# A change to a kernel

A Trainium2 kernel in raw Bass. Each change is traced through the code before it is run; then its result is given, and at the end why.

## The inputs

From the reference program:

~~~python
kernel_name = 'mk_flamingo_gated_d4_seqx_r8_96be85'
~~~

The reference program's inputs, by name, type and shape:

~~~text
x: float32 [4, 256, 256]
ctx_1024: float32 [4, 256, 128]
g_xattn: float32 [4]
g_ffn: float32 [4]
L0_xattn_Wq: float32 [128, 128]
L0_xattn_bq: float32 [128]
L0_xattn_Wk: float32 [128, 128]
L0_xattn_bk: float32 [128]
L0_ffn_gate_w: float32 [64, 256]
L0_ffn_w_gate: float32 [64, 256, 128]
L0_ffn_w_up: float32 [64, 256, 128]
L0_ffn_w_down: float32 [64, 128, 256]
L1_xattn_in_proj_w: float32 [256, 128]
L1_xattn_conv_w: float32 [256, 4]
L1_xattn_conv_b: float32 [256]
L1_xattn_x_proj_w: float32 [40, 256]
L1_xattn_dt_proj_w: float32 [256, 8]
L1_xattn_dt_proj_b: float32 [256]
L1_xattn_A_log: float32 [256, 16]
L1_xattn_D: float32 [256]
L1_ffn_A: float32 [64, 16, 256]
L1_ffn_B: float32 [64, 256, 16]
L1_ffn_W: float32 [256, 256]
L1_ffn_bias: float32 [256]
L2_xattn_Wq: float32 [256, 2048]
L2_xattn_Wk: float32 [128, 2048]
L2_xattn_Wv: float32 [128, 2048]
L2_xattn_Wo: float32 [2048, 256]
L2_xattn_gq: float32 [128]
L2_xattn_gk: float32 [128]
L2_ffn_Wr: float32 [8, 256]
L2_ffn_Wg: float32 [8, 176, 256]
L2_ffn_Wu: float32 [8, 176, 256]
L2_ffn_Wd: float32 [8, 256, 176]
L2_ffn_Wsg: float32 [352, 256]
L2_ffn_Wsu: float32 [352, 256]
L2_ffn_Wsd: float32 [256, 352]
L3_xattn_in_proj_w: float32 [256, 128]
L3_xattn_conv_w: float32 [256, 1, 4]
L3_xattn_conv_b: float32 [256]
L3_xattn_x_proj_w: float32 [40, 256]
L3_xattn_dt_proj_w: float32 [256, 8]
L3_xattn_dt_proj_b: float32 [256]
L3_xattn_A_log: float32 [256, 16]
L3_xattn_D: float32 [256]
L3_ffn_gate_w: float32 [32, 256]
L3_ffn_Wg: float32 [32, 256, 96]
L3_ffn_Wu: float32 [32, 256, 96]
L3_ffn_Wd: float32 [32, 96, 256]
L3_ffn_cWg: float32 [16, 256, 128]
L3_ffn_cWu: float32 [16, 256, 128]
L3_ffn_cWd: float32 [16, 128, 256]
~~~

## The kernel

This version passes the check below. Parts that the changes do not touch are left out, as marked.

~~~python
from contextlib import ExitStack
import concourse.bass as bass
from concourse import mybir
F32 = mybir.dt.float32
BF16 = mybir.dt.bfloat16
I32 = mybir.dt.int32
U32 = mybir.dt.uint32
ALU = mybir.AluOpType
ACT = mybir.ActivationFunctionType
AX_X = mybir.AxisListType.X
ds = bass.ds
P = 128
B, S, D = 4, 256, 256
C = 128
T = B * S
NT = T // P
HD = D // P
TPB = S // P
HALF = 512
# ... lines 20 to 24 left out
class Link:
    def __init__(self, eng, sem):
        self.eng, self.sem, self.base, self.i, self.per, self.n = eng, sem, 0, None, 0, 0
# ... lines 28 to 33 left out
    def __call__(self, ins):
        ins.then_inc(self.sem, 1)
        if self.i is None:
            self.base += 1
            self.eng.wait_ge(self.sem, self.base)
        else:
            self.n += 1
            self.eng.wait_ge(self.sem, self.i * self.per + (self.base + self.n))
def flamingo_kernel(nc, A, out):
    with ExitStack() as ctx:
        def sb(name, shape, dt=F32):
            return ctx.enter_context(nc.sbuf_tensor(name, shape, dt))
# ... lines 46 to 48 left out
        bank = [ctx.enter_context(nc.psum_tensor(f"bank{i}", [P, HALF], F32)) for i in range(8)]
# ... lines 50 to 57 left out
        rstd = sb("rstd", [P, NT])
# ... lines 59 to 62 left out
        def area(at, *shape):
            n = 1
            for k in shape:
                n *= k
            assert at + n <= ARENA, (at, n)
            v = arena[:, at:at + n]
            if len(shape) == 2:
                v = v.rearrange("p (a b) -> p a b", a=shape[0])
            elif len(shape) == 3:
                v = v.rearrange("p (a b c) -> p a b c", a=shape[0], b=shape[1])
            return v
# ... lines 74 to 80 left out
        gwT = sb("gwT", [P, HD, 64])
# ... lines 82 to 97 left out
        def prep_sp(sp):
# ... lines 99 to 105 left out
            sp.dma_start(gates[:, 0, :], A["g_xattn"].rearrange("(a n) -> a n", a=1).to_broadcast([P, LAYERS])).then_inc(s_ld_g, 16)
            sp.dma_start(gates[:, 1, :], A["g_ffn"].rearrange("(a n) -> a n", a=1).to_broadcast([P, LAYERS])).then_inc(s_ld_g, 16)
            ssm_loads_sp(sp)
        def prep_pool(pool):
            link = pool_link
            link(nc.gpsimd.memset(ident[:, :], 0.0))
            nc.gpsimd.affine_select(out=ident[:, :], in_=ident[:, :], compare_op=ALU.not_equal, fill=1.0, base=0,
                                    pattern=[[-1, P]], channel_multiplier=1).then_inc(s_const, 1)
            nc.gpsimd.memset(minus_half[:, :], -0.5).then_inc(s_const, 1)
        def prep_pe(pe, first, last_group):
            if first == 0:
                pe.wait_ge(s_const, 2)
            for n in range(first, last_group):
                blocks, dst = prep_groups[n]
# ... lines 120 to 125 left out
                if n == 4:
                    pe.wait_ge(s_center[0], 2)
                    pe.wait_ge(s_ld_ssm, 16 * 18)
                    pe.wait_ge(s_yT, NT // 2)
# ... lines 130 to 137 left out
        def prep_act(act, first, last_group):
            for n in range(first, last_group):
                blocks, dst = prep_groups[n]
                act.wait_ge(s_prep_t, n + 1)
                nc.scalar.copy(dst, bank[n % 2][0:dst.shape[0], 0:dst.shape[1]]).then_inc(s_prep, 1)
# ... lines 143 to 149 left out
        s_yT = sem("s_yT")
# ... lines 151 to 162 left out
        def norm_dve(dve, k):
            for j in range(NT // 2):
                dve.wait_ge(s_rstd, NT // 2 * k + j + 1)
                for i in (2 * j, 2 * j + 1):
                    nc.vector.tensor_scalar(y[:, i, :], x[:, i, :], moments[:, i, 0:1], rstd[:, i:i + 1],
                                            ALU.subtract, ALU.mult).then_inc(s_y, 1)
# ... lines 169 to 173 left out
        def norm_pe(pe, k, t, use=None):
            for j in range(NT // 2):
                pe.wait_ge(s_y, NT * k + 2 * j + 2)
                m = t * NT // 2 + j
                if m >= 2:
                    pe.wait_ge(s_yT, m - 1)
                for h in range(HD):
                    for i in range(2):
                        last = nc.tensor.transpose(bank[m % 2][:, (2 * h + i) * P:(2 * h + i + 1) * P],
                                                   y[:, 2 * j + i, h * P:(h + 1) * P], ident[:, :])
                last.then_inc(s_yT_t, 1)
                if use and j:
                    pe.wait_ge(s_yT, m)
                    use(j - 1)
            if use:
                pe.wait_ge(s_yT, (t + 1) * NT // 2)
                use(NT // 2 - 1)
        def centered_dve(dve, rows):
# ... lines 192 to 194 left out
            nc.vector.tensor_scalar(rows, rows, moments[0:n, 0, 0:1], None, ALU.subtract).then_inc(s_center[0], 1)
        def rows_turn_pe(pe, b, t, banks):
            m = t * NT // 2 + b
            if m >= 2:
                pe.wait_ge(s_yT, m - 1)
            for h in range(HD):
                for i in range(2):
                    last = nc.tensor.transpose(bank[banks[b % 2]][:, (2 * h + i) * P:(2 * h + i + 1) * P],
                                               x[:, 2 * b + i, h * P:(h + 1) * P], ident[:, :])
            last.then_inc(s_yT_t, 1)
        def rows_turn_act(act, b, t, banks):
            act.wait_ge(s_yT_t, t * NT // 2 + b + 1)
            nc.scalar.copy(yT[:, :, 2 * b * P:(2 * b + 2) * P],
                           bank[banks[b % 2]][:, :].rearrange("p (h n) -> p h n", h=HD)).then_inc(s_yT, 1)
        def pair_logits(to, width, weights):
            def use(j):
                for i in (2 * j, 2 * j + 1):
                    for h in range(HD):
                        use.last = nc.tensor.matmul(to[:, i * width:(i + 1) * width], yT[:, h, i * P:(i + 1) * P],
                                                    weights[:, h, :], start=(h == 0), stop=(h == HD - 1))
            return use
        def norm_act(act, t):
            for j in range(NT // 2):
                m = t * NT // 2 + j
                act.wait_ge(s_yT_t, m + 1)
                nc.scalar.copy(yT[:, :, 2 * j * P:(2 * j + 2) * P],
                               bank[m % 2][:, :].rearrange("p (h n) -> p h n", h=HD)).then_inc(s_yT, 1)
        SSM = ("L1_xattn_", "L3_xattn_")
        DI, DS, DR, DC = 256, 16, 8, 4
        HC = DI // P
        NB = 4
        GB = DS // NB
# ... lines 227 to 272 left out
        s_ssm_B = [sem(f"s_ssm_B{r}") for r in range(2)]
        s_ssm_C = [sem(f"s_ssm_C{r}") for r in range(2)]
# ... lines 275 to 295 left out
        def ssm_loads_sp(sp):
            for m, name in enumerate(SSM):
# ... lines 298 to 307 left out
                for dst, src in loads:
                    sp.dma_start(dst, src).then_inc(s_ld_ssm, 16)
            sp.dma_start(g_wr[:, :], A["L2_ffn_Wr"]).then_inc(s_ld_ssm, 16)
            sp.dma_start(e_gw[:, :], A["L3_ffn_gate_w"]).then_inc(s_ld_ssm, 16)
        def ssm_A_act(act):
            act.wait_ge(s_ld_ssm, 16 * 18)
            flat = ssm_A[:, :, :, :].rearrange("p m c n -> p (m c n)")
            act_link(nc.scalar.activation(flat, flat, ACT.Exp))
            nc.scalar.mul(flat, flat, -1.0).then_inc(s_A, 1)
# ... lines 317 to 337 left out
        def ssm_u_act(act, m):
            for c in range(HC):
                act.wait_ge(s_sp_v, HC * m + c + 1)
                nc.scalar.activation(ssm_u[:, c, :], ssm_v[:, c, :], ACT.Silu).then_inc(s_sp_u, 1)
# ... lines 342 to 347 left out
        def ssm_conv_dve(dve, m, c, taps):
            dve.wait_ge(s_sp_pad, 4 * m + 2 * c + 2)
            v = ssm_v[:, c, :].rearrange("p (b l) -> p b l", b=B)
            for k in taps:
                tap = ssm_pad[:, B * c:B * (c + 1), k:k + S]
                if k == 0:
                    dve_link(nc.vector.tensor_scalar(v, tap, conv_w[:, m, c, 0:1], ssm_par[:, 0, m, c:c + 1],
                                                     ALU.mult, ALU.add))
                else:
                    last = nc.vector.scalar_tensor_tensor(out=v, in0=tap, scalar=conv_w[:, m, c, k:k + 1], in1=v,
                                                          op0=ALU.mult, op1=ALU.add)
                    if k < DC - 1:
                        dve_link(last)
                    else:
                        last.then_inc(s_sp_v, 1)
# ... lines 363 to 380 left out
        def ssm_dt_act(act, m, c):
            nc.scalar.activation(ssm_y[:, m, :, c, :], ssm_u[:, c, :].rearrange("p (b l) -> p b l", b=B), ACT.Copy,
                                 scale=ssm_par[:, 2, m, c:c + 1])
            for h in range(2):
                cols = slice(h * HALF, (h + 1) * HALF)
                act.wait_ge(s_sp_dtp, 4 * m + 2 * c + h + 1)
                bias = ssm_par[:, 1, m, c:c + 1]
# ... lines 388 to 390 left out
                nc.scalar.activation(ssm_delta[:, c, cols], ssm_e[:, c, cols], ACT.Copy, bias=2.0).then_inc(s_sp_e, 1)
# ... lines 392 to 450 left out
        def ssm_row_sp(sp, m, b, g, k):
            dst, sems = ((ssm_B, s_ssm_B), (ssm_C, s_ssm_C))[k]
            src = bc_rows[m][ds(b, 1), k * DS + g * NB:k * DS + (g + 1) * NB, :].rearrange("a n l -> a (n l)")
            sp.dma_start(dst[:, g % 2, :], src.to_broadcast([P, NB * S])).then_inc(sems[g % 2], 16)
# ... lines 455 to 467 left out
        def ssm_in_product(dve, m, b, j):
# ... lines 469 to 471 left out
            dve.wait_ge(s_ssm_B[g % 2], turns * 16 + 16)
# ... lines 473 to 493 left out
        def ssm_hC(eng, ops, m, b, j):
# ... lines 495 to 498 left out
            eng.wait_ge(s_ssm_C[g % 2], turns * 16 + 16)
            if not (isinstance(b, int) and b == 0 and j < 2):
                eng.wait_ge((s_ssm_sum, s_ssm_red)[m], b * GB * HC + (j - 1))
# ... lines 502 to 531 left out
        def ssm_out_dve(dve, m, b):
            for c in range(HC):
                dve.wait_ge(s_ssm_red, b * GB * HC + (GB - 1) * HC + c + 1)
                row = ssm_y[:, m, ds(b, 1), c, :].rearrange("p a l -> p (a l)")
                nc.vector.tensor_tensor(row, row, ssm_acc[:, c, :], ALU.add).then_inc(s_ssm_red_y, 1)
        def ssm_sum_dve(dve, m, b):
            dve.wait_ge(s_ssm_sum, m * GROUPS + (b + 1) * GB * HC)
# ... lines 539 to 545 left out
        s_z_x = sem("s_z_x")
# ... lines 547 to 551 left out
        def gated_dve(dve, m, k):
# ... lines 553 to 558 left out
            for b in range(B + 1):
# ... lines 560 to 563 left out
                if b:
                    dve.wait_ge(s_z_t, m * B + b)
                    rows = x[:, TPB * (b - 1):TPB * b, :].rearrange("p a n -> p (a n)")
                    nc.vector.scalar_tensor_tensor(out=rows, in0=bank[b % 2][:, :], scalar=tanh_g[:, 0, 2 * m + 1:2 * m + 2],
                                                   in1=rows, op0=ALU.mult, op1=ALU.add).then_inc(s_z_x, 1)
                    norm_stats(dve, range(TPB * (b - 1), TPB * b), s_z_x, m * B + b)
        def gated_pe(pe, m, turned=None):
            for b in range(B):
                pe.wait_ge(s_z_prod, m * B + b + 1)
                if b >= 2:
                    pe.wait_ge(s_z_x, m * B + b - 1)
# ... lines 575 to 581 left out
        att_q = area(0, T)
        att_k = area(T, T)
        att_e = area(2 * T, 2, TPB, S)
        att_T = area(2 * T + 2 * TPB * S, 2, TPB, S)
# ... lines 586 to 597 left out
        s_l0_x = sem("s_l0_x")
        def l0x_pe(pe):
# ... lines 600 to 605 left out
            l0x_pe_energy(pe, 0)
            l0x_pe_energy(pe, 1)
            norm_pe(pe, 0, 0)
# ... lines 609 to 635 stand in the diff
                pe.wait_ge(s_l0_exp, TPB * (b - 1))
            for i in range(TPB):
                last = nc.tensor.matmul(energy[:, i * S:(i + 1) * S],
# ... lines 639 to 641 left out
        def l0x_pe_out(pe, b):
# ... lines 643 to 652 left out
            pe.wait_ge(s_yT, NT // 2)
            if b >= 2:
                pe.wait_ge(s_l0_x, b - 1)
# ... lines 656 to 661 left out
        def l0x_act(act):
            for w in range(2):
                for h in range(2):
                    act.wait_ge(s_l0_qkp, 2 * w + h + 1)
                    dst = (att_q, att_k)[w][:, h * HALF:(h + 1) * HALF]
                    nc.scalar.activation(dst, bank[2 + 2 * w + h][:, :], ACT.Identity,
                                         bias=bqk[:, w:w + 1]).then_inc(s_l0_qk, 1)
            norm_act(act, 0)
            for b in range(B):
# ... lines 671 to 673 left out
                for i in range(TPB):
                    nc.scalar.activation(att_e[:, b % 2, i, :], bank[2 + b % 2][:, i * S:(i + 1) * S], ACT.Exp,
                                         bias=att_top[:, b % 2, i:i + 1],
                                         accum_out=att_sum[:, b % 2, i:i + 1]).then_inc(s_l0_exp, 1)
                if b == 0:
                    prep_act(act, 4, len(prep_groups))
# ... lines 680 to 690 stand in the diff
                act.wait_ge(s_l0_out, b - 1)
            nc.scalar.copy(att_T[:, b % 2, :, :].rearrange("p a b -> p (a b)"), bank[4 + b % 2][:, :]).then_inc(s_l0_attT, 1)
        def l0x_dve(dve):
# ... lines 694 to 702 left out
            for b in range(B):
                dve.wait_ge(s_l0_energy, b + 1)
                if b >= 2:
# ... lines 706 to 718 stand in the diff
        def l0x_dve_add(dve, b):
            dve.wait_ge(s_l0_out, b + 1)
# ... lines 721 to 723 left out
            nc.vector.scalar_tensor_tensor(out=rows, in0=bank[b % 2][:, :], scalar=tanh_g[:, 0, 0:1], in1=rows,
                                           op0=ALU.mult, op1=ALU.add).then_inc(s_l0_x, 1)
            norm_stats(dve, range(TPB * b, TPB * (b + 1)), s_l0_x, b + 1)
        E0, K0, CAP, F0 = 64, 8, 128, 128
        PAIRS = E0 // 2
        RING, WRING, TURN = 4, 8, 8
# ... lines 730 to 736 stand in the diff
        f0_eq = area(at, K0, E0); at += K0 * E0
        F0_W = at
# ... lines 739 to 749 left out
        f0_more = area(F0_W, SUMS - 1, NT * D)
# ... lines 751 to 753 left out
        r_oc = arena[:, r_at:r_at + 2 * K0 * CAP].rearrange("p (r k c) -> p r k c", r=2, k=K0)
        r_eq = arena[:, r_at + 2 * K0 * CAP:r_at + 2 * K0 * (CAP + E0)].rearrange("p (r k e) -> p r k e", r=2, k=K0)
        f0_mask = sb("f0_mask", [P, NT, E0], BF16)
        tri = sb("tri", [P, P], BF16)
        ones_b = sb("ones_b", [P, P], BF16)
        iota_e = sb("iota_e", [P, E0])
        iota_c = sb("iota_c", [P, CAP])
        token_1 = sb("token_1", [P, NT])
        slots = sb("slots", [P, E0], I32)
        f0_top = sb("f0_top", [P, NT])
        f0_sum = sb("f0_sum", [P, NT])
        f0_w = sb("f0_w", [P, NT, K0])
        slot_w = sb("slot_w", [P, E0])
        put = sb("put", [P, E0], I32)
        slot_none = sb("slot_none", [P, E0])
        none_row = sb("none_row", [P, 1])
# ... lines 770 to 773 left out
        s_f0_logit = sem("s_f0_logit")
        s_f0_top = sem("s_f0_top")
# ... lines 776 to 799 left out
        s_f0_sum = [sem(f"s_f0_sum{a}") for a in range(SUMS)]
        def f0_added(eng, m):
            eng.wait_ge(s_f0_sum[m % SUMS], 16 * (m // SUMS + 1))
# ... lines 803 to 809 stand in the diff
        todo = [w for c in range(HC) for w in f0_work[c]] + [("group", q // TURN, q % TURN) for q in range(GROUPS)]
        cost = [(6.5, 6.9, 3.7)[w[2]] if w[0] == "dt" else 4.75 for w in todo]
# ... lines 812 to 820 left out
        def f0_const_pool(pool):
            nc.gpsimd.memset(f0_zero, 0.0).then_inc(s_f0_zero, 1)
            nc.gpsimd.iota(none_row[:, :], [[1, 1]], base=T + 1, channel_multiplier=1, allow_small_or_imprecise_dtypes=True)
            pool_link(nc.gpsimd.memset(tri[:, :], 1.0))
            nc.gpsimd.affine_select(out=tri[:, :], in_=tri[:, :], compare_op=ALU.is_gt, fill=0.0, base=0,
                                    pattern=[[1, P]], channel_multiplier=-1)
# ... lines 827 to 832 stand in the diff
            def load(n):
                for m, name in enumerate(("L0_ffn_w_gate", "L0_ffn_w_up", "L0_ffn_w_down")):
# ... lines 835 to 838 left out
                    sp.dma_start(f0_weight(m, n), src[:, ds(2 * n, 2), :]).then_inc(s_f0_w[n % WRING], 16)
            return load
# ... lines 841 to 849 stand in the diff
                load(n)
            sp.wait_ge(s_l0_x, B)
            sp.dma_start(f0_sums[0][0:T, :].rearrange("(i p) d -> p i d", p=P), x[:, :, :]).then_inc(s_f0_init, 16)
# ... lines 853 to 857 left out
            sp.dma_start(l1_bias[:, :], A["L1_ffn_bias"].rearrange("(a n) -> a n", a=1).to_broadcast([P, D])).then_inc(s_l1_ld, 16)
            sp.wait_ge(s_f0_init, 16)
            sp.wait_ge(s_f0_yrows, 16)
            sp.wait_ge(s_f0_logit, 1)
# ... lines 862 to 868 left out
            for n in range(PAIRS):
# ... lines 870 to 883 left out
                for b, j in f0_groups[n]:
                    g = b * GB + j // HC + 2
                    if j % HC == HC - 1 and g < B * GB:
                        ssm_load_sp(sp, 0, g // GB, g % GB)
            for m in range(E0 - SUMS, E0):
                f0_added(sp, m)
            sp.wait_ge(s_f0_d, PAIRS)
            for b in range(B):
                tiles = slice(TPB * b, TPB * (b + 1))
                for a, rows in enumerate(f0_sums[0:2]):
                    dst = x if a == 0 else f0_more[:, a - 1, :].rearrange("p (i d) -> p i d", d=D)
                    sp.dma_start(dst[:, tiles, :], rows[0:T, :].rearrange("(i p) d -> p i d", p=P)[:, tiles, :]
                                 ).then_inc(s_f0_more[b], 16)
        def f0_pool(pool):
            pool.wait_ge(s_f0_slots, 1)
            pool.wait_ge(s_f0_yrows, 16)
            def gather(n):
                if n >= RING:
                    pool.wait_ge(s_f0_T, n - RING + 1)
                for e in range(2):
                    nc.gpsimd.indirect_dma_start(
                        out=f0_xg[:, n % RING, e, :], out_offset=None, in_=y_rows,
                        in_offset=bass.IndirectOffsetOnAxis(ap=slots[:, 2 * n + e:2 * n + e + 1], axis=0),
                        oob_is_err=True).then_inc(s_f0_xg[n % RING], 16)
            def scatter(n):
                pool.wait_ge(s_f0_ye, n + 1)
                if n == 0:
                    pool.wait_ge(s_f0_clear, 16 * CLEARS)
                    pool.wait_ge(s_f0_init, 16)
                for e in range(2):
                    m = 2 * n + e
                    if m >= SUMS:
                        f0_added(pool, m - SUMS)
                    nc.gpsimd.indirect_dma_start(
                        out=f0_sums[m % SUMS], out_offset=bass.IndirectOffsetOnAxis(ap=put[:, m:m + 1], axis=0),
                        in_=f0_ye[:, n % RING, e * D:(e + 1) * D], in_offset=None, oob_is_err=True, compute_op=ALU.add).then_inc(s_f0_sum[m % SUMS], 16)
            LATE = RING + 2
            for n in range(PAIRS + LATE):
                if n < PAIRS:
                    gather(n)
# ... lines 924 to 929 stand in the diff
            for i in range(NT):
                for j in range(i + 1):
                    last = nc.tensor.matmul(bank[3][:, i * E0:(i + 1) * E0], tri[:, :] if j == i else ones_b[:, :],
                                            f0_mask[:, j, :], start=(j == 0), stop=(j == i))
            last.then_inc(s_f0_rank, 1)
            for i in range(NT):
                pe.wait_ge(s_f0_rhs, i + 1)
                pe.wait_ge(s_f0_oc, i + 1)
                for k in range(K0):
                    last = nc.tensor.matmul(bank[2][:, 0:2 * E0], r_oc[:, i % 2, k, :], r_rhs[:, i % 2, k, :],
# ... lines 940 to 983 left out
                        ssm_pe(pe, 0, b, j)
            down(*args(PAIRS - 1))
# ... lines 986 to 998 stand in the diff
            for i in range(NT):
                act.wait_ge(s_f0_eq, i + 1)
                if i >= 2:
                    act.wait_ge(s_f0_place, i - 1)
                nc.scalar.activation(r_rhs[:, i % 2, :, 0:E0], r_eq[:, i % 2, :, :], ACT.Copy, scale=token_1[:, i:i + 1])
                for k in range(K0):
                    last = nc.scalar.activation(r_rhs[:, i % 2, k, E0:2 * E0], r_eq[:, i % 2, k, :], ACT.Copy,
                                                scale=f0_w[:, i, k:k + 1])
# ... lines 1007 to 1012 left out
            def silu(n, r, m):
# ... lines 1014 to 1016 left out
                nc.scalar.activation(f0_sg[:, m, :], bank[2 + m][:, 0:2 * P], ACT.Tanh,
                                     scale=0.5).then_inc(s_f0_sg, 1)
            def evict(n, r, m):
# ... lines 1020 to 1023 left out
                for e in range(2):
                    last = nc.scalar.activation(f0_ye[:, r, e * D:(e + 1) * D], bank[4 + m][:, e * D:(e + 1) * D], ACT.Copy,
                                                scale=slot_w[:, 2 * n + e:2 * n + e + 1])
                last.then_inc(s_f0_ye, 1)
            act.wait_ge(s_f0_clear, 16 * CLEARS)
# ... lines 1029 to 1039 left out
        def f0_more_act(act):
            for m in range(E0 - SUMS, E0):
                f0_added(act, m)
            for b in range(B):
                tiles = slice(TPB * b, TPB * (b + 1))
                more = f0_more[:, SUMS - 2, :].rearrange("p (i d) -> p i d", d=D)
                rows = f0_sums[SUMS - 1][0:T, :].rearrange("(i p) d -> p i d", p=P)
                nc.scalar.dma_start(more[:, tiles, :], rows[:, tiles, :]).then_inc(s_f0_more[b], 16)
# ... lines 1048 to 1058 stand in the diff
                                             f0_sum[:, :].unsqueeze(2).to_broadcast([P, NT, E0]), ALU.mult))
            for i in range(NT):
                last = nc.vector.max(f0_w[:, i, :], f0_prob[:, i, :])
# ... lines 1062 to 1072 left out
            dve.wait_ge(s_f0_clear, 16 * CLEARS)
            for i in range(NT):
                if i >= 2:
                    dve.wait_ge(s_f0_rhs, i - 1)
                nc.vector.tensor_tensor(r_eq[:, i % 2, :, :], iota_e[:, :].unsqueeze(1).to_broadcast([P, K0, E0]),
                                        f0_if[:, i, :].unsqueeze(2).to_broadcast([P, K0, E0]),
                                        ALU.is_equal).then_inc(s_f0_eq, 1)
                dve.wait_ge(s_f0_eq, i + 1)
                dve_link(nc.vector.tensor_tensor(
                    prod, r_eq[:, i % 2, :, :], bank[3][:, i * E0:(i + 1) * E0].unsqueeze(1).to_broadcast([P, K0, E0]),
                    ALU.mult))
                dve_link(nc.vector.tensor_reduce(f0_pos[:, i, :], prod, AX_X, ALU.add))
                if i >= 2:
                    dve.wait_ge(s_f0_place, i - 1)
                nc.vector.tensor_tensor(r_oc[:, i % 2, :, :], iota_c[:, :].unsqueeze(1).to_broadcast([P, K0, CAP]),
                                        f0_pos[:, i, :].unsqueeze(2).to_broadcast([P, K0, CAP]),
                                        ALU.is_equal).then_inc(s_f0_oc, 1)
            dve.wait_ge(s_f0_place, NT)
            dve_link(nc.vector.tensor_scalar(slots[:, :], bank[2][:, 0:E0], 1.0, 0.0, ALU.subtract, ALU.max))
            dve.sem_inc(s_f0_slots, 1)
            dve.wait_ge(s_f0_const, 1)
            dve_link(nc.vector.tensor_scalar(slot_none[:, :], bank[2][:, 0:E0], 0.0, none_row[:, 0:1], ALU.is_equal, ALU.mult))
            nc.vector.scalar_tensor_tensor(out=put[:, :], in0=bank[2][:, 0:E0], scalar=-1.0, in1=slot_none[:, :],
                                           op0=ALU.add, op1=ALU.add)
            dve_link(nc.vector.tensor_scalar(slot_w[:, :], bank[2][:, E0:2 * E0], tanh_g[:, 1, 0:1], None, ALU.mult))
# ... lines 1098 to 1120 left out
            for b in range(B):
                dve.wait_ge(s_f0_more[b], 16 * SUMS)
                rows = x[:, TPB * b:TPB * (b + 1), :].rearrange("p a n -> p (a n)")
                more = f0_more[:, :, TPB * b * D:TPB * (b + 1) * D]
                dve_link(nc.vector.tensor_tensor(rows, rows, more[:, 0, :], ALU.add))
                nc.vector.tensor_tensor(rows, rows, more[:, 1, :], ALU.add).then_inc(s_f0_x, 1)
# ... lines 1127 to 1173 left out
        def turn_pe(pe, groups, banks, written, copied, loads={}):
            for n, (blocks, dst) in enumerate(groups):
                if n in loads:
                    (loaded, base), count = loads[n]
                    pe.wait_ge(loaded, base + count)
# ... lines 1179 to 1186 left out
        def turn_act(act, groups, banks, written, copied):
            for n, (blocks, dst) in enumerate(groups):
                act.wait_ge(written[0], written[1] + n + 1)
                nc.scalar.copy(dst, bank[banks[n % 2]][0:dst.shape[0], 0:dst.shape[1]]).then_inc(copied[0], 1)
# ... lines 1191 to 1193 left out
        def l1_prep_act(act):
            for n, (blocks, dst) in enumerate(l1_groups):
                act.wait_ge(s_l1_pt, n + 1)
                scaled = 4 <= n < 8
                nc.scalar.activation(dst, bank[(2, 3)[n % 2]][0:dst.shape[0], 0:dst.shape[1]], ACT.Copy,
                                     scale=1.0 / (K1 * K1) if scaled else 1.0).then_inc(s_l1_prep, 1)
        def l1_pe(pe):
            norm_pe(pe, 3, 2)
            pe.wait_ge(s_yT, 3 * NT // 2)
# ... lines 1203 to 1215 left out
            for i in range(NT):
                dst = bank[i % 2][:, 0:D]
# ... lines 1218 to 1254 left out
        def l1_dve(dve):
            V = nc.vector
            dve.wait_ge(s_z_x, B)
            norm_dve(dve, 3)
            def choose(i):
# ... lines 1260 to 1275 left out
                V.tensor_reduce(l1_v[:, i % 2, :], l1_mv.rearrange("p (a r) -> p r a", r=R1), AX_X, ALU.add).then_inc(s_l1_v, 1)
# ... lines 1277 to 1402 left out
        def x_pe(pe):
# ... lines 1404 to 1522 left out
            pe.wait_ge(s_yT, 4 * NT // 2)
# ... lines 1524 to 1534 left out
        def x_act(act):
# ... lines 1536 to 1541 left out
            def keys_squares(g, r, n):
                act.wait_ge(s_x_Kc, 2 * g + n + 1)
                after(act, s_x_kve, g)
                for t in range(4 * n, 4 * n + 4):
                    last = nc.scalar.activation(x_ksq[:, t, :], x_k[:, NT * r + t, :], ACT.Square,
                                                accum_out=x_kss[:, t:t + 1])
# ... lines 1548 to 1560 left out
            def wv_wo_copy(g, r):
                act.wait_ge(s_x_M, g + 1)
                after(act, s_x_wo, 4 * g - 4)
                nc.scalar.activation(x_M[:, r, :], bank[1][:, 0:D], ACT.Copy,
                                     scale=tanh_g[:, 0, 2:3]).then_inc(s_x_Mc[0], 1)
            def keys_turn_copy(g, r):
                if isinstance(g, int) and g == 0:
                    act.wait_ge(s_x_gqk, 1)
                for n in range(2):
                    act.wait_ge(s_x_kt, 2 * g + n + 1)
                    after(act, s_x_S, 4 * g - 4)
                    nc.scalar.activation(x_kT[:, r, n * HALF:(n + 1) * HALF], bank[n][:, :], ACT.Copy,
                                         scale=x_gqk[:, 0:1]).then_inc(s_x_kTc, 1)
# ... lines 1574 to 1599 left out
            def step(i, k, b, first=False):
# ... lines 1601 to 1605 left out
                for t in range(TPB):
                    last = nc.scalar.activation(x_P[:, b % 2, t * S:(t + 1) * S], bank[4 + b % 2][:, t * S:(t + 1) * S], ACT.Exp,
                                                bias=x_nb[:, b % 2, t:t + 1], scale=x_rq[:, k % 2, TPB * b + t:TPB * b + t + 1],
                                                accum_out=x_sum[:, b, t:t + 1])
# ... lines 1610 to 1624 left out
        def x_dve(dve):
# ... lines 1626 to 1653 left out
            def step(i, k, b, ago=2):
# ... lines 1655 to 1661 left out
                V.tensor_reduce(x_top[:, par, :], bank[4 + par][:, :].rearrange("p (t n) -> p t n", t=TPB), AX_X, ALU.max,
                                negate=True).then_inc(s_x_top, 1)
# ... lines 1664 to 1750 left out
        def wait(eng, signal, value):
            eng.wait_ge(signal[0], signal[1] + value)
# ... lines 1753 to 1865 left out
        def g_pe(pe):
            wait(pe, s_g_prep, 3)
            logits = pair_logits(bank[6], E2, g_wrT)
            norm_pe(pe, 5, 4, logits)
            logits.last.then_inc(s_g_logit[0], 1)
# ... lines 1871 to 1932 left out
        def g_dve(dve):
# ... lines 1934 to 1937 left out
            logits = bank[6][:, 0:NT * E2].rearrange("p (i e) -> p i e", i=NT)
            dve_link(V.tensor_reduce(g_top[:, :], logits, AX_X, ALU.max))
            V.tensor_tensor(g_p[:, :, :], logits, g_top[:, :].unsqueeze(2).to_broadcast([P, NT, E2]),
                            ALU.subtract).then_inc(s_g_top[0], 1)
# ... lines 1942 to 1995 left out
        E3, F3, K3, GROUP3 = 32, 96, 4, 2
        E3S, F3S, SMALL = E3 // GROUP3, 128, 0.05
        TILES = T * K3 // P + E3
        RUN = (T * K3 - E3) // P + E3
        assert TILES == E0 and F3S == P and RUN < TILES
        at = 0
        e_w = arena[:, at:at + E3 * HD * 2 * F3].rearrange(
            "p (e h n) -> p e h n", e=E3, h=HD); at += E3 * HD * 2 * F3
        e_cw = arena[:, at:at + E3S * HD * 2 * F3S].rearrange("p (e h n) -> p e h n", e=E3S, h=HD); at += E3S * HD * 2 * F3S
# ... lines 2005 to 2011 stand in the diff
        e_xgT = scan_y[:, 4 * D:8 * D].rearrange("p (r n) -> p r n", r=4)
        e_sg = scan_y[:, 8 * D:10 * D].rearrange("p (r n) -> p r n", r=2)
        e_h = scan_y[:, 10 * D:12 * D].rearrange("p (r n) -> p r n", r=2)
        e_hT = scan_y[:, 12 * D:14 * D].rearrange("p (r n) -> p r n", r=2)
        e_ye = ctxT[:, :].rearrange("p (r n) -> p r n", r=4)
        e_eq = yT[:, 0, :].rearrange("p (i k e) -> p i k e", i=NT, k=K3)
        e_eq2 = yT[:, 1, :].rearrange("p (i k e) -> p i k e", i=NT, k=K3)
# ... lines 2019 to 2025 left out
        e_wk = sb("e_wk", [P, NT, K3])
        e_wsum = sb("e_wsum", [P, NT])
        e_locf = sb("e_locf", [P, NT, K3])
        e_loc = sb("e_loc", [P, NT, K3], I32)
        e_low = sb("e_low", [P, NT, K3], I32)
# ... lines 2031 to 2035 left out
        e_tabf = e_sig[:, :, :].rearrange("p i e -> p (i e)")[0:1, 0:TILES]
        e_tab = sb("e_tab", [1, TILES], I32)
        s_e_new = sem("s_e_new")
        s_e_tab_ready = sem("s_e_tab")
        s_center, s_e_tab = (s_e_tab_ready, 0), (s_e_tab_ready, 2)
        s_e_pad = sem("s_e_pad")
# ... lines 2042 to 2048 stand in the diff
        e_oc = scan_y[:, 0:2 * K3 * P].rearrange("p (r k c) -> p r k c", r=2, k=K3)
        e_ot = scan_y[:, 4 * D:4 * D + 2 * K3 * E0].rearrange("p (r k t) -> p r k t", r=2, k=K3)
        e_rhs = scan_y[:, 6 * D:6 * D + 4 * K3 * E0].rearrange("p (r k t) -> p r k t", r=2, k=K3)
        s_e_xg = [(s, 2 * 16 * PAIRS // RING) for s in s_f0_xg] + [(sem(f"s_e_xg{r}"), 0) for r in range(4, XR)]
        s_e_T, s_e_xgT, s_e_gu, s_e_sg, s_e_mul, s_e_Ht, s_e_d, s_e_ye = (
            (s, PAIRS) for s in (s_f0_T, s_f0_xgT, s_f0_gu, s_f0_sg, s_f0_h, s_f0_act, s_f0_d, s_f0_ye))
# ... lines 2055 to 2062 stand in the diff
            for w, kind in enumerate("gu"):
                src = A["L3_ffn_" + name + kind].rearrange("e (h p) i -> p h e i", p=P)
                for h in range(HD):
                    sp.dma_start(dst[:, first:last, h, w * n:(w + 1) * n], src[:, h, first:last, :]).then_inc(s_e_ld[0], 16)
# ... lines 2067 to 2069 left out
            sp.dma_start(e_cwd, A["L3_ffn_cWd"].rearrange("e i n -> i e n")).then_inc(s_e_ld[0], 16)
            e_load_sp(sp, e_cw, F3S, "cW", E_EARLY, E3S)
        def e_sp(sp):
# ... lines 2073 to 2102 stand in the diff
                    if t >= XR:
                        wait(pool, s_e_T, t - XR + 1)
                    nc.gpsimd.indirect_dma_start(
                        out=e_xg[:, t % XR, :], out_offset=None, in_=y_rows,
                        in_offset=bass.IndirectOffsetOnAxis(ap=slots[:, t:t + 1], axis=0),
                        oob_is_err=True).then_inc(s_e_xg[t % XR][0], 16)
                if t >= LATE:
                    scatter(t - LATE)
        def e_route_pe(pe):
            logits = pair_logits(bank[2], E3, e_gwT)
            def rows_turn(b):
                pe.wait_ge(s_z_x, B + b + 1)
                rows_turn_pe(pe, b, 5, (3, 4))
                if b:
                    rows_logits(b - 1)
            def rows_logits(b):
                pe.wait_ge(s_yT, 5 * NT // 2 + b + 1)
                logits(b)
            gated_pe(pe, 1, rows_turn)
            rows_turn(B - 1)
            rows_logits(B - 1)
            logits.last.then_inc(s_e_logit[0], 1)
# ... lines 2125 to 2132 left out
            for i in range(NT):
                wait(pe, s_e_rhs, i + 1)
                wait(pe, s_e_oc, i + 1)
                for k in range(K3):
                    last = nc.tensor.matmul(bank[5][:, 0:2 * TILES], e_oc[:, i % 2, k, :], e_rhs[:, i % 2, k, :],
                                            start=(i == 0 and k == 0), stop=(i == NT - 1 and k == K3 - 1))
# ... lines 2139 to 2213 left out
        def e_act(act):
            for b in range(B):
                rows_turn_act(act, b, 5, (3, 4))
            wait(act, s_e_top, 1)
            nc.scalar.activation(e_sig[:, :, :], e_pos[:, :, :], ACT.Exp, scale=-1.0).then_inc(s_e_exp[0], 1)
            act.wait_ge(s_e_new, 1)
            nc.scalar.activation(e_p[:, :, :], e_p[:, :, :], ACT.Exp).then_inc(s_e_exp[0], 1)
            for i in range(NT):
# ... lines 2222 to 2228 stand in the diff
                last.then_inc(s_e_rhs[0], 1)
            wait(act, s_e_ld, 16 * EL)
            flat = e_cwd.rearrange("p c n -> p (c n)")
# ... lines 2232 to 2256 left out
        def e_dve(dve):
            V = nc.vector
            dve.wait_ge(s_z_x, 2 * B)
            norm_dve(dve, 7)
            wait(dve, s_e_logit, 1)
            V.tensor_tensor(e_pos[:, :, :], bank[2][:, 0:NT * E3].rearrange("p (i e) -> p i e", i=NT),
                            rstd[:, :].unsqueeze(2).to_broadcast([P, NT, E3]), ALU.mult).then_inc(s_e_top[0], 1)
            wait(dve, s_e_top, 1)
            dve_link(V.tensor_reduce(e_top[:, :], e_pos[:, :, :], AX_X, ALU.max))
            V.tensor_tensor(e_p[:, :, :], e_pos[:, :, :], e_top[:, :].unsqueeze(2).to_broadcast([P, NT, E3]),
                            ALU.subtract).then_inc(s_e_new, 1)
# ... lines 2268 to 2292 left out
            dve_link(V.scalar_tensor_tensor(out=e_wk[:, :, :], in0=e_wk[:, :, :], scalar=tanh_g[:, 1, 3:4],
                                            in1=e_wsum[:, :].unsqueeze(2).to_broadcast([P, NT, K3]), op0=ALU.mult, op1=ALU.mult))
            wait(dve, s_e_rank, 1)
            dve_link(V.tensor_scalar(e_tot[:, :], bank[4][:, 0:E3], 1.0 / P, None, ALU.mult))
            dve_link(V.tensor_tensor(e_ge[:, :, :], e_tot[:, :].unsqueeze(2).to_broadcast([P, E3, NT]),
                                     iota_e[:, 0:NT].unsqueeze(1).to_broadcast([P, E3, NT]), ALU.is_gt))
            V.memset(e_base[:, :], 1.0)
            dve_link(V.tensor_reduce(e_tiles[:, :], e_ge[:, :, :], AX_X, ALU.add))
            dve_link(V.tensor_tensor_scan(e_cum[:, :], e_base[:, :], e_tiles[:, :], 0.0, ALU.mult, ALU.add))
            dve_link(V.tensor_tensor(e_base[:, :], e_cum[:, :], e_tiles[:, :], ALU.subtract))
            dve_link(V.tensor_scalar(e_base[:, :], e_base[:, :], float(P), None, ALU.mult))
            dve_link(V.tensor_tensor(e_pos[:, :, :], bank[3][:, 0:NT * E3].rearrange("p (i e) -> p i e", i=NT),
                                     e_base[:, :].unsqueeze(1).to_broadcast([P, NT, E3]), ALU.add))
            for i in range(NT):
                last = V.tensor_tensor(e_eq2[:, i, :, :], e_eq[:, i, :, :],
                                       e_pos[:, i, :].unsqueeze(1).to_broadcast([P, K3, E3]), ALU.mult)
            dve_link(last)
            dve_link(V.tensor_reduce(e_locf[:, :, :], e_eq2, AX_X, ALU.add))
            dve_link(V.tensor_copy(e_loc[:, :, :], e_locf[:, :, :]))
            dve_link(V.tensor_scalar(e_low[:, :, :], e_loc[:, :, :], P - 1, None, ALU.bitwise_and))
            dve_link(V.tensor_scalar(e_loc[:, :, :], e_loc[:, :, :], P.bit_length() - 1, None, ALU.logical_shift_right))
# ... lines 2314 to 2316 left out
            def tile_experts(part):
                if part == 0:
                    dve_link(V.tensor_tensor(row, iota_e[0:1, 0:TILES].unsqueeze(2).to_broadcast([1, TILES, E3]),
                                             e_cum[0:1, :].unsqueeze(1).to_broadcast([1, TILES, E3]), ALU.is_ge))
                elif part == 1:
                    dve_link(V.tensor_reduce(e_tabf, row, AX_X, ALU.add))
# ... lines 2323 to 2328 left out
            for i in range(NT):
                if i in (2, 4, 6):
                    tile_experts(i // 2 - 1)
                if i >= 2:
                    wait(dve, s_e_rhs, i - 1)
# ... lines 2334 to 2345 stand in the diff
            dve.sem_inc(s_e_slots[0], 1)
            def mult(t, r):
# ... lines 2348 to 2351 left out
            def evict(t, r, turns):
                wait(dve, s_e_d, t + 1)
                if not (static(t) and t < 4):
                    wait(dve, s_e_st[r], turns * 16)
                V.tensor_scalar(e_ye[:, r, :], bank[6 + r % 2][:, 0:D], slot_w[:, ds(t, 1)], None, ALU.mult).then_inc(s_e_ye[0], 1)
            def step(t, k, turns):
                if not (static(t) and t >= RUN):
                    mult(t, k % 4)
# ... lines 2360 to 2377 stand in the diff
        def _(sp):
            prep_sp(sp)
# ... lines 2380 to 2402 left out
        def _(act):
# ... lines 2404 to 2410 left out
            ssm_u_act(act, 1)
# ... lines 2412 to 2462 left out
~~~

## The check

Each version is built for the chip and then run in the instruction-level simulator with its race detector on. The run must end, and the outputs must be finite and agree with the reference within bounds. A version can fail by a data race, a semaphore race, a deadlock, NaN or inf, wrong values, a read of memory that it has not written, or a refusal by the build. The simulator fills memory that was never written with NaN and refuses most reads of bytes that still belong to an earlier tile. The race detector takes semaphore waits and drains, with what follows from them, as order. Queue order serves between TensorE's matmuls and transposes, except in the row-tile case below; on another engine it does not order a compute instruction's write after an earlier compute instruction's read, whatever the distance. It also counts as data races, when nothing orders them, two engines on one PSUM bank and 32-partition quadrant, reads included; two matmuls from different row tiles of one tiling mode into one bank and quadrant; and two Pool instructions in which different Q7 cores both read or both write the same 16 partitions, the cores being counted from each operand's start partition. A wait on an engine's compute instruction covers its earlier compute instructions. Most reads of SBUF or PSUM bytes last written under another tensor's name are refused, padding included.

## Change 1, to the kernel above

~~~diff
--- before.py
+++ after.py
@@ -609,27 +609,12 @@
             prep_pe(pe, 4, len(prep_groups))
             ssm_in_pe(pe, 0)
             pe.wait_ge(s_sp_pad, 4)
-            logits = pair_logits(bank[2], E0, gwT)
-            def rows_turn(b):
-                pe.wait_ge(s_l0_x, b + 1)
-                rows_turn_pe(pe, b, 1, (6, 7))
-            def rows_logits(b):
-                pe.wait_ge(s_yT, NT // 2 + b + 1)
-                logits(b)
             for b in range(B):
                 if b >= 2:
                     l0x_pe_energy(pe, b)
                 if b >= 1:
                     l0x_pe_out(pe, b - 1)
-                if b >= 2:
-                    rows_turn(b - 2)
             l0x_pe_out(pe, B - 1)
-            rows_turn(B - 2)
-            for b in range(B - 1):
-                rows_logits(b)
-            rows_turn(B - 1)
-            rows_logits(B - 1)
-            logits.last.then_inc(s_f0_logit, 1)
         def l0x_pe_energy(pe, b):
             energy = bank[2 + b % 2]
             if b >= 2:
@@ -680,11 +665,9 @@
                     ssm_in_act(act, 0)
                 if b >= 1:
                     l0x_act_turn(act, b - 1)
-                if b >= 2:
-                    rows_turn_act(act, b - 2, 1, (6, 7))
             l0x_act_turn(act, B - 1)
-            for b in range(B - 2, B):
-                rows_turn_act(act, b, 1, (6, 7))
+            ssm_u_act(act, 0)
+            ssm_A_act(act)
         def l0x_act_turn(act, b):
             act.wait_ge(s_l0_attTp, b + 1)
             if b >= 2:
@@ -706,13 +689,13 @@
                     dve.wait_ge(s_l0_exp, TPB * (b - 1))
                 nc.vector.tensor_reduce(att_top[:, b % 2, :], bank[2 + b % 2][:, :].rearrange("p (i n) -> p i n", i=TPB),
                                         AX_X, ALU.max, negate=True).then_inc(s_l0_top, 1)
-                ssm_conv_dve(dve, 0, 0, (b,))
                 dve.wait_ge(s_l0_exp, TPB * (b + 1))
                 dve_link(nc.vector.reciprocal(att_inv[:, b % 2, :], att_sum[:, b % 2, :]))
                 for i in range(TPB):
                     last = nc.vector.tensor_scalar(att_e[:, b % 2, i, :], att_e[:, b % 2, i, :],
                                                    att_inv[:, b % 2, i:i + 1], None, ALU.mult)
                 last.then_inc(s_l0_att, 1)
+                ssm_conv_dve(dve, 0, b // 2, range(2 * (b % 2), 2 * (b % 2) + 2))
                 if b >= 1:
                     l0x_dve_add(dve, b - 1)
             l0x_dve_add(dve, B - 1)
@@ -730,7 +713,7 @@
         y_rows = nc.dram_tensor("y_rows", [T, D], F32, kind="Internal").ap()
         SUMS = 3
         f0_sums = [nc.dram_tensor(f"f0_sums{e}", [T + CAP, D], F32, kind="Internal").ap() for e in range(SUMS)]
-        e_sums = [nc.dram_tensor(f"e_sums{e}", [T + CAP, D], F32, kind="Internal").ap() for e in range(2)]
+        e_rows = nc.dram_tensor("e_rows", [4 * T + E0 * CAP, D], F32, kind="Internal").ap()
         at = 0
         f0_prob = area(at, NT, E0); at += NT * E0
         f0_left = area(at, NT, E0); at += NT * E0
@@ -803,7 +786,7 @@
         s_f0_zero = sem("s_f0_zero")
         s_f0_init = sem("s_f0_init")
         s_f0_clear = sem("s_f0_clear")
-        CLEARS = 8
+        CLEARS = 5
         s_f0_more = [sem(f"s_f0_more{b}") for b in range(B)]
         s_f0_x = sem("s_f0_x")
         f0_work = [[("dt", c, part) for part in range(3)] for c in range(HC)]
@@ -827,6 +810,9 @@
             nc.gpsimd.memset(ones_b[:, :], 1.0)
             nc.gpsimd.iota(iota_e[:, :], [[1, E0]], base=0, channel_multiplier=0, allow_small_or_imprecise_dtypes=True)
             nc.gpsimd.iota(iota_c[:, :], [[1, CAP]], base=0, channel_multiplier=0, allow_small_or_imprecise_dtypes=True)
+            nc.gpsimd.iota(e_tok[:, :, :], [[P * K3, NT], [1, K3]], base=1, channel_multiplier=K3,
+                           allow_small_or_imprecise_dtypes=True)
+            nc.gpsimd.iota(e_none[:, :], [[P, TILES]], base=K3 * T + 1, channel_multiplier=1, allow_small_or_imprecise_dtypes=True)
             nc.gpsimd.iota(token_1[:, :], [[P, NT]], base=1, channel_multiplier=1,
                            allow_small_or_imprecise_dtypes=True).then_inc(s_f0_const, 1)
         def f0_weights_sp(sp):
@@ -841,9 +827,9 @@
         def f0_sp(sp):
             load = f0_weights_sp(sp)
             sp.wait_ge(s_f0_zero, 1)
-            for rows in f0_sums[1:] + e_sums[1:]:
+            for rows in f0_sums[1:]:
                 sp.dma_start(rows[0:T, :].rearrange("(i p) d -> p i d", p=P), f0_zero).then_inc(s_f0_clear, 16)
-            for rows in f0_sums + e_sums:
+            for rows in f0_sums:
                 sp.dma_start(rows[T:T + CAP, :], f0_zero[:, 0, :]).then_inc(s_f0_clear, 16)
             sp.wait_ge(s_l0_out, B)
             for n in range(RING):
@@ -924,6 +910,9 @@
                 if n >= LATE:
                     scatter(n - LATE)
         def f0_pe(pe):
+            logits = pair_logits(bank[2], E0, gwT)
+            norm_pe(pe, 1, 1, logits)
+            logits.last.then_inc(s_f0_logit, 1)
             ssm_dt_pe(pe, 0)
             pe.wait_ge(s_f0_mask, 1)
             pe.wait_ge(s_f0_const, 1)
@@ -986,13 +975,12 @@
             for b, j in f0_groups[PAIRS - 1]:
                 ssm_pe(pe, 0, b, j)
         def f0_act_eng(act):
+            norm_act(act, 1)
             act.wait_ge(s_f0_top, 1)
             for i in range(NT):
                 last = nc.scalar.activation(f0_prob[:, i, :], bank[2][:, i * E0:(i + 1) * E0], ACT.Exp,
-                                            bias=f0_top[:, i:i + 1], scale=rstd[:, i:i + 1], accum_out=f0_sum[:, i:i + 1])
+                                            bias=f0_top[:, i:i + 1], accum_out=f0_sum[:, i:i + 1])
             last.then_inc(s_f0_exp, 1)
-            ssm_A_act(act)
-            ssm_u_act(act, 0)
             ssm_dbl_act(act, 0)
             for c in range(HC):
                 ssm_dt_act(act, 0, c)
@@ -1048,11 +1036,9 @@
         def f0_dve(dve):
             dve.wait_ge(s_l0_x, B)
             norm_dve(dve, 1)
-            ssm_conv_dve(dve, 0, 1, range(DC))
             dve.wait_ge(s_f0_logit, 1)
-            dve_link(nc.vector.tensor_reduce(f0_top[:, :], bank[2][:, :].rearrange("p (i e) -> p i e", i=NT), AX_X, ALU.max,
-                                             negate=True))
-            nc.vector.tensor_tensor(f0_top[:, :], f0_top[:, :], rstd[:, :], ALU.mult).then_inc(s_f0_top, 1)
+            nc.vector.tensor_reduce(f0_top[:, :], bank[2][:, :].rearrange("p (i e) -> p i e", i=NT), AX_X, ALU.max,
+                                    negate=True).then_inc(s_f0_top, 1)
             dve.wait_ge(s_f0_exp, 1)
             dve_link(nc.vector.reciprocal(f0_sum[:, :], f0_sum[:, :]))
             dve_link(nc.vector.tensor_tensor(f0_prob[:, :, :], f0_prob[:, :, :],
@@ -2005,7 +1991,7 @@
         e_wd = area(at, E3, D); at += E3 * D
         e_cwd = area(at, E3S, D); at += E3S * D
         assert at <= ARENA
-        e_more = area(0, NT, D)
+        e_more = area(0, NT, K3, D)
         XR = 8
         e_xg = y
         scan_y = ssm_y[:, :, :, :, :].rearrange("p m b c l -> p (m b c l)")
@@ -2042,7 +2028,6 @@
         s_e_logit, s_e_top, s_e_exp, s_e_mask, s_e_rank = (
             (s, 1) for s in (s_f0_logit, s_f0_top, s_f0_exp, s_f0_mask, s_f0_rank))
         s_e_yrows, s_e_slots = (s_f0_yrows, 16), (s_f0_slots, 2)
-        s_e_init = (s_f0_init, 16)
         s_e_ot, s_e_rhs, s_e_oc, s_e_place = (s_f0_eq, NT), (s_f0_rhs, NT), (s_f0_oc, NT), (s_f0_place, NT)
         e_lowf = sb("e_lowf", [P, NT, K3])
         e_hif = sb("e_hif", [P, NT, K3])
@@ -2055,8 +2040,10 @@
         s_e_hTc = (s_x_O, H * B)
         s_e_st = [(sem(f"s_e_st{r}"), 0) for r in range(4)]
         s_e_ld = (s_x_w[0], 16 * H // 2)
-        s_e_more = [(s, 16 * SUMS) for s in s_f0_more]
+        s_e_back = [(s, 16 * SUMS) for s in s_f0_more] + [(s, 16 * B * GB) for s in s_ssm_B + s_ssm_C]
         s_e_x = (s_f0_x, B)
+        e_tok = sb("e_tok", [P, NT, K3])
+        e_none = sb("e_none", [P, TILES])
         EL = 14
         E_EARLY = -(-(SSM_AT - E3 * HD * 2 * F3) // (HD * 2 * F3S))
         def e_load_sp(sp, dst, n, name, first, last):
@@ -2073,30 +2060,22 @@
             wait(sp, s_g_x, 4)
             e_load_sp(sp, e_w, F3, "W", 0, E3)
             e_load_sp(sp, e_cw, F3S, "cW", 0, E_EARLY)
-            sp.wait_ge(s_z_x, 2 * B)
-            sp.dma_start(e_sums[0][0:T, :].rearrange("(i p) d -> p i d", p=P), x[:, :, :]).then_inc(s_e_init[0], 16)
             sp.wait_ge(s_y, 8 * NT)
             sp.dma_start(y_rows.rearrange("(i p) d -> p i d", p=P), y[:, :, :]).then_inc(s_e_yrows[0], 16)
             for r in range(4):
                 wait(sp, s_e_st[r], 16 * len(range(r, RUN, 4)))
-            for b in range(B):
-                tiles = slice(TPB * b, TPB * (b + 1))
-                for dst, rows in ((x, e_sums[0]), (e_more, e_sums[1])):
-                    sp.dma_start(dst[:, tiles, :], rows[0:T, :].rearrange("(i p) d -> p i d", p=P)[:, tiles, :]
-                                 ).then_inc(s_e_more[b][0], 16)
+            for i in range(NT):
+                sp.dma_start(e_more[:, i, :, :], e_rows[i * P * K3:(i + 1) * P * K3, :].rearrange("(p k) d -> p k d", k=K3)
+                             ).then_inc(s_e_back[i][0], 16)
         def e_pool(pool):
             norm_pool(pool, 7)
             wait(pool, s_e_slots, 1)
             wait(pool, s_e_yrows, 16)
             def scatter(t):
                 wait(pool, s_e_ye, t + 1)
-                if t >= 2:
-                    wait(pool, s_e_st[(t - 2) % 4], 16 * ((t - 2) // 4 + 1))
-                if t == 0:
-                    wait(pool, s_e_init, 16)
                 nc.gpsimd.indirect_dma_start(
-                    out=e_sums[t % 2], out_offset=bass.IndirectOffsetOnAxis(ap=put[:, t:t + 1], axis=0),
-                    in_=e_ye[:, t % 4, :], in_offset=None, oob_is_err=True, compute_op=ALU.add).then_inc(s_e_st[t % 4][0], 16)
+                    out=e_rows, out_offset=bass.IndirectOffsetOnAxis(ap=put[:, t:t + 1], axis=0),
+                    in_=e_ye[:, t % 4, :], in_offset=None, oob_is_err=True).then_inc(s_e_st[t % 4][0], 16)
             LATE = XR + 3
             for t in range(RUN + LATE):
                 if t < RUN:
@@ -2222,7 +2201,6 @@
                 wait(act, s_e_ot, i + 1)
                 if i >= 2:
                     wait(act, s_e_place, i - 1)
-                nc.scalar.activation(e_rhs[:, i % 2, :, 0:TILES], e_ot[:, i % 2, :, :], ACT.Copy, scale=token_1[:, i:i + 1])
                 for k in range(K3):
                     last = nc.scalar.activation(e_rhs[:, i % 2, k, TILES:2 * TILES], e_ot[:, i % 2, k, :], ACT.Copy,
                                                 scale=e_wk[:, i, k:k + 1])
@@ -2334,12 +2312,17 @@
                     wait(dve, s_e_place, i - 1)
                 V.tensor_tensor(e_ot[:, i % 2, :, :], iota_e[:, 0:TILES].unsqueeze(1).to_broadcast([P, K3, TILES]),
                                 e_hif[:, i, :].unsqueeze(2).to_broadcast([P, K3, TILES]), ALU.is_equal).then_inc(s_e_ot[0], 1)
+                wait(dve, s_e_ot, i + 1)
+                V.tensor_tensor(e_rhs[:, i % 2, :, 0:TILES], e_ot[:, i % 2, :, :],
+                                e_tok[:, i, :].unsqueeze(2).to_broadcast([P, K3, TILES]), ALU.mult)
                 V.tensor_tensor(e_oc[:, i % 2, :, :], iota_c[:, :].unsqueeze(1).to_broadcast([P, K3, P]),
                                 e_lowf[:, i, :].unsqueeze(2).to_broadcast([P, K3, P]), ALU.is_equal).then_inc(s_e_oc[0], 1)
             wait(dve, s_e_place, NT)
-            dve_link(V.tensor_scalar(slots[:, :], bank[5][:, 0:TILES], 1.0, 0.0, ALU.subtract, ALU.max))
+            dve_link(V.tensor_scalar(put[:, :], bank[5][:, 0:TILES], 1.0, 0.0, ALU.subtract, ALU.max))
+            dve_link(V.tensor_scalar(slots[:, :], put[:, :], K3.bit_length() - 1, None, ALU.logical_shift_right))
             dve.sem_inc(s_e_slots[0], 1)
-            dve_link(V.tensor_scalar(slot_none[:, :], bank[5][:, 0:TILES], 0.0, none_row[:, 0:1], ALU.is_equal, ALU.mult))
+            dve_link(V.scalar_tensor_tensor(out=slot_none[:, :], in0=bank[5][:, 0:TILES], scalar=0.0, in1=e_none[:, :],
+                                            op0=ALU.is_equal, op1=ALU.mult))
             V.scalar_tensor_tensor(out=put[:, :], in0=bank[5][:, 0:TILES], scalar=-1.0, in1=slot_none[:, :],
                                    op0=ALU.add, op1=ALU.add)
             dve_link(V.tensor_copy(slot_w[:, :], bank[5][:, TILES:2 * TILES]))
@@ -2360,18 +2343,19 @@
                 if not (static(t) and t < 2):
                     evict(t - 2, (k - 2) % 4, turns * (XR // 4) + (k - 2) // 4)
             e_steps(dve, step)
-            for b in range(B):
-                wait(dve, s_e_more[b], 32)
-                rows = x[:, TPB * b:TPB * (b + 1), :].rearrange("p a n -> p (a n)")
-                more = e_more[:, TPB * b:TPB * (b + 1), :].rearrange("p a n -> p (a n)")
-                V.tensor_tensor(rows, rows, more, ALU.add).then_inc(s_e_x[0], 1)
+            for i in range(NT):
+                wait(dve, s_e_back[i], 16)
+                four = e_more[:, i, :, :]
+                dve_link(V.tensor_tensor(four[:, 0:2, :], four[:, 0:2, :], four[:, 2:4, :], ALU.add))
+                dve_link(V.tensor_tensor(four[:, 0, :], four[:, 0, :], four[:, 1, :], ALU.add))
+                V.tensor_tensor(x[:, i, :], x[:, i, :], four[:, 0, :], ALU.add).then_inc(s_e_x[0], 1)
         s_out = sem("s_out")
         def store_sp(sp):
             rows = out.rearrange("b (h p) d -> p (b h) d", p=P)
-            for b in range(B):
-                wait(sp, s_e_x, b + 1)
-                sp.dma_start(rows[:, TPB * b:TPB * (b + 1), :], x[:, TPB * b:TPB * (b + 1), :]).then_inc(s_out, 16)
-            sp.wait_ge(s_out, 16 * B)
+            for i in range(NT):
+                wait(sp, s_e_x, i + 1)
+                sp.dma_start(rows[:, i, :], x[:, i, :]).then_inc(s_out, 16)
+            sp.wait_ge(s_out, 16 * NT)
         dve_link, pool_link, act_link = Link(nc.vector, s_dve), Link(nc.gpsimd, s_pool), Link(nc.scalar, s_act)
         block = ctx.enter_context(nc.Block())
         @block.sync
~~~

### Trace

1. Hunks in order.
- l0x_pe: drops rows_turn and rows_logits (banks 6, 7; `s_yT_t`, `s_f0_logit`, bank 2).
- l0x_act: drops the turn copies; adds `ssm_u_act(act, 0)` and `ssm_A_act(act)` at the end.
- l0x_dve: conv taps regrouped over b and moved after `s_l0_att`.
- DRAM: two `e_sums` become `e_rows` [12288, 256].
- `CLEARS` goes from 8 to 5, and the zeroing loops shrink.
- Pool constants: `e_tok`, `e_none`.
- f0_pe, f0_act_eng, f0_dve: norm 1 through y, banks 0 and 1, yT; rstd scaling removed.
- `e_more` becomes [NT, K3, D]; `s_e_init` and `s_e_more` go; `s_e_back` arrives.
- e_sp, e_pool: plain scatter to `e_rows`, eight read-backs.
- e_act, e_dve: first half of `e_rhs`, then put, slots, `slot_none`; final sums; stores per i.

2. Turn counts. `norm_pe(pe, 1, 1, logits)` has m = 4..7. It waits `s_yT` 3, 4, 5, 6 and raises `s_yT_t` to 5..8. `norm_act(act, 1)` waits 5..8 and raises `s_yT` to 8. The removed turns also had t=1 and the same four increments, so later values such as `s_yT, 3*NT//2` hold. At the end PE waits `s_yT` 8, so every Act copy has left banks 0 and 1.

3. Does transpose m=4 hit bank 0 while DVE still adds from it? PE first waits `s_y` 8+2=10. DVE issues norm 1 after `dve.wait_ge(s_l0_x, B)`, its own last add, so the reads of banks 0 and 1 are complete. The yT overwrite by Act follows `s_yT_t` 5, an increment on a PE instruction later than every l0x_pe_out matmul. The Trainium skill's TensorE page has matmuls complete in program order.

4. Logits in bank 2: 8*64 = 512 columns, one bank. Each i runs h=0 with start and h=1 without, closed before the next i, so the clearing of bits by a start (PSUM page) breaks no open group. Energy b=2 in bank 2 was read by DVE and Act before `s_l0_att` 3, on which the attention output of b=2 depends.

5. Values. With y normalised, the logits need no rstd, and both the top and the Exp drop it. If gwT is row-centred, y sums to zero along D, so the product is the same. `f0_top` still holds the negated maximum and is published by `s_f0_top`.

6. Conv split. b=0: c=0 taps 0,1; b=1: c=0 taps 2,3; b=2: c=1 taps 0,1; b=3: c=1 taps 2,3. Taps 0..2 are linked and tap 3 raises `s_sp_v`, giving 1 and 2. Is there a cycle at b=0? DVE waits `s_sp_pad` 2 after giving `s_l0_top` 1 and `s_l0_att` 1. Act has finished Exp b=0 and runs prep_act and ssm_in_act, while PE has already passed energies 0 and 1. Nothing printed there needs DVE's later work. At the end Act waits `s_sp_v` 2, which DVE raises at b=3 before add(2); DVE's later adds need PE, which needs the Act turn of b=3, already issued. No cycle.

7. ssm_u is written earlier now. Its address is in left-out lines. `ssm_v[:, 0]` was already written during attention, but that does not place ssm_u; this stays open. `ssm_A` is filled by loads under `s_ld_ssm`, which ssm_A_act waits for.

8. Clears: `f0_sums[1:]` gives 2 and `f0_sums` gives 3, total 5 = CLEARS. f0 needs `s_f0_init` 16 only, and that DMA remains.

9. Constants. `e_tok` = 1 + 512*i + 4*p + k = 1 + 4*token + k. `e_none` = 4097 + 128*t + p. Both iotas precede the token_1 iota that raises `s_f0_const`; DVE waits that in f0_dve, long before e_dve. All start at partition 0, so each Q7 core keeps its own partitions. Growth is 128 + 256 bytes.

10. Routing ring. At i=0 DVE writes `e_ot[0]`, waits `s_e_ot` 1, writes the first half of `e_rhs[0]`, then `e_oc` raising `s_e_oc`. Act fills only the second half. PE waits `s_e_rhs` and `s_e_oc`; the latter covers the earlier DVE multiply. At i=2 DVE waits `s_e_rhs` 1 and `s_e_place` 1 before overwriting slot 0. Is DVE's own earlier read of `e_ot[0]` ordered before that write? `s_e_oc` 1 covers it, PE waits on it, and `s_e_place` 1 returns. At i=7 the waits are 6 and 6, the same pattern. Closed by `wait(dve, s_e_place, i - 1)`.

11. Decode. put = max(bank-1, 0), linked; slots = put >> 2 since `K3.bit_length() - 1` is 2, an integer shift on I32 like the `e_loc` line. Largest slot is 4095 >> 2 = 1023. Then put is rewritten as bank - 1 + none. Empty places give 4096 + 128*t + p, at most 4096 + 128*63 + 127 = 12287, the last row. The rewrite follows the link on slots, and scatter sees put through `s_e_ye`. `scalar_tensor_tensor` takes one PSUM input and one SBUF input, which is legal.

12. Scatters carry no wait on one another. Can two name a row? Each chosen pair (token, k) has one place, and empty rows differ by t and p, so every index is distinct across the 63 tiles. No accumulation remains, so the read-modify-write hazard of the DMA page does not apply. A detector working by tensor rather than by row would object; the page texts do not decide that. `e_ye` reuse is still held by `wait(dve, s_e_st[r], turns * 16)`.

13. Read-back. Sp waits all of `s_e_st`: 16, 16, 16, 15 scatters = 63. Rows 0..4095 are then all written. Row i*512 + 4p + k lands in `e_more[p, i, k]`, matching step 9. `e_more` is 8192 floats, inside the 12288 of `e_w`, whose matmul reads precede `s_e_ye` and hence the scatters.

14. `s_e_back`: `s_f0_more` base is 48, from two Sp loads and one Act load. For `s_ssm_B[r]` each m loads 4*4 rows, 8 per parity; two m give 16 = B*GB, so base 256. The same holds for C. Four plus four makes eight semaphores, and each `wait 16` has one new DMA.

15. Final sums. The two halves are linked, the next add is linked, then x is written. x in SBUF is still the residual: the old reload is gone, and so is every use of `s_e_init` that could have freed x for scratch. DVE's norm 7 reads of x precede `s_y` 64, waited by Sp before the read-backs, so the write to x is ordered. Stores wait `s_f0_x` 4+i+1, and `s_out` ends at 128.

16. The riskiest new access is the unordered scatter into `e_rows`; it closes by the distinct `e_none` and `e_tok` values. The ssm_u address and the detector's granularity are the remaining doubts, and neither shows a fault. The forecast is a pass, with a data race as the main alternative.

Verdict before the run: it passes the check (chance of passing: 77 in 100).

### Result

The version passed the check. It also gave the right result on a Trainium2 chip.

## Why change 1 passed

A near version failed with a semaphore race:

~~~text
SemaphoreRace: DVE (I-8191) waits for semaphore $193 s_f0_more0 >= 64, which can be met by SP (I-588) (incremented it to 64) and also by SP (I-589) (incremented it to 80): on hardware the wait may pass after either.
~~~

From that version to this one:

~~~diff
--- before.py
+++ after.py
@@ -2041,5 +2041,5 @@
         s_e_st = [(sem(f"s_e_st{r}"), 0) for r in range(4)]
         s_e_ld = (s_x_w[0], 16 * H // 2)
-        s_e_more = [(s, 16 * SUMS) for s in s_f0_more]
+        s_e_back = [(s, 16 * SUMS) for s in s_f0_more] + [(s, 16 * B * GB) for s in s_ssm_B + s_ssm_C]
         s_e_x = (s_f0_x, B)
         e_tok = sb("e_tok", [P, NT, K3])
@@ -2067,5 +2067,5 @@
             for i in range(NT):
                 sp.dma_start(e_more[:, i, :, :], e_rows[i * P * K3:(i + 1) * P * K3, :].rearrange("(p k) d -> p k d", k=K3)
-                             ).then_inc(s_e_more[i // TPB][0], 16)
+                             ).then_inc(s_e_back[i][0], 16)
         def e_pool(pool):
             norm_pool(pool, 7)
@@ -2345,5 +2345,5 @@
             e_steps(dve, step)
             for i in range(NT):
-                wait(dve, s_e_more[i // TPB], 16 * (i % TPB + 1))
+                wait(dve, s_e_back[i], 16)
                 four = e_more[:, i, :, :]
                 dve_link(V.tensor_tensor(four[:, 0:2, :], four[:, 0:2, :], four[:, 2:4, :], ALU.add))
~~~

The easiest place to break is the read-back: `f0_more`-style semaphores are reused, and Sp now issues eight loads with no wait between them while DVE consumes them one by one. `wait(dve, s_e_back[i], 16)` is safe because `s_e_back` gives each load its own semaphore. Four come from `s_f0_more` at base 16*SUMS = 48. Four come from `s_ssm_B + s_ssm_C` at base 16*B*GB = 256: 4*4 row loads for each of two m, half to each parity, make 16 increments of 16. Each wait (64 or 272) needs its single load in full.

The near version put two loads on `s_e_more[i // TPB]` and waited `16 * (i % TPB + 1)`. For i = 0 that is 48 + 16 = 64, exactly the message: I-588 brings `s_f0_more0` to 64, I-589 to 80, and either can meet the wait. The deciding rule is in the message and in the DMA page: two DMAs in flight on one semaphore let a later one's engine completions fill an earlier wait. The earlier kernel waited for 32, both loads of the pair, so no partial count was used there.

The plain scatters are also safe: `e_tok` and `e_none` give every place its own row, up to 12287.

The trace in hindsight. Step 14 decided it: it recounted bases 48 and 256 and found one new DMA behind each `wait 16`, the property the near version lacks, though step 16 ranked the scatter as the riskiest access instead. The result settles step 12's doubt in the simulator: the detector did not object to scatters on distinct rows of one tensor. It also settles step 7's open doubt about the ssm_u address, as no race was reported and the outputs agree with the reference. Step 7 rested on left-out lines, and step 5's row-centred gwT was an assumption about lines not printed.

To carry over. When a wait for a group of DMA loads is split into a wait per load, check that no two loads in flight share a semaphore, and recount the base value of each reused one.
